# A change to a kernel

A Trainium2 kernel in Tile for eight cores. Each change is traced through the code before it is run; then its result is given, and at the end why.

## The inputs

From the reference program:

~~~python
kernel_name = 'mk_seq_preln_d1_jaxref_r8_5135a7'
~~~

The reference program's inputs, by name, type and shape, before any split over the cores:

~~~text
L0_attn_x: bfloat16 [32, 256, 128]
L0_attn_Wq: bfloat16 [128, 1024]
L0_attn_bq: bfloat16 [1024]
L0_attn_Wk: bfloat16 [128, 1024]
L0_attn_bk: bfloat16 [1024]
L0_attn_Wv: bfloat16 [128, 1024]
L0_attn_bv: bfloat16 [1024]
L0_attn_Wo: bfloat16 [1024, 128]
L0_attn_bo: bfloat16 [128]
L0_ffn_w_gate: bfloat16 [352, 128]
L0_ffn_w_up: bfloat16 [352, 128]
L0_ffn_w_down: bfloat16 [128, 352]
~~~

## The kernel

This version passes the check below. Parts that the changes do not touch are left out, as marked.

~~~python
import contextlib
from concourse import bass, mybir
from concourse.kernels.custom_comms.operand import get_peer_info
from concourse.libnrt import PhysicalAddress
from concourse.replica_groups import logical_to_physical_core_id
F32 = mybir.dt.float32
BF = mybir.dt.bfloat16
FP16 = mybir.dt.float16
U16 = mybir.dt.uint16
ALU = mybir.AluOpType
ACTF = mybir.ActivationFunctionType
AX = mybir.AxisListType
OFF = 1.0 / 16.0
EPS = 1e-5
NB = 4
WS = 16.0
D = 128
HD = 1024
I = 352
NBLK_I = I // 16
NSEND = 8
NSCYC = 0.46
LEAD = 9000.0
GROUPS = [(0, 0, 2), (1, 0, 2), (2, 0, 2), (3, 0, 1), (3, 1, 1)]
NLAST = 2
LAT = {"PE": 0, "DVE": 127, "ACT": 120, "POOL": 110, "SP": 0, "DMA": 0}
XLAT = 195
class Plan:
    def __init__(self):
        self.ops, self.writers, self.lead = [], {}, 0.0
    def op(self, eng, dur, fn, r=(), w=(), alloc=None, free=(), at=0):
        k = len(self.ops)
        deps = sorted({d for key in r for d in self.writers[key]})
        for key in w:
            self.writers.setdefault(key, []).append(k)
        self.ops.append(dict(eng=eng, dur=dur, fn=fn, deps=deps, alloc=alloc, free=free, at=at, lead=self.lead))
    def schedule(self, nbanks):
        ops = self.ops
        n = len(ops)
        lat = lambda a, b: LAT[a["eng"]] if a["eng"] == b["eng"] else XLAT
        succ = [[] for _ in range(n)]
        for k, o in enumerate(ops):
            for d in o["deps"]:
                succ[d].append(k)
        tail = [0.0] * n
        for k in reversed(range(n)):
            o = ops[k]
            tail[k] = o["dur"] + max((tail[j] + lat(o, ops[j]) for j in succ[k]), default=0)
        left = [len(o["deps"]) for o in ops]
        ready = [o["at"] for o in ops]
        pool = {k for k in range(n) if left[k] == 0}
        clock, banks, owner, order = {}, [0.0] * nbanks, {}, []
        while pool:
            best = None
            for k in pool:
                o = ops[k]
                t = max(ready[k], clock.get(o["eng"], 0))
                if o["alloc"]:
                    free = [x for x in banks if x is not None]
                    if not free:
                        continue
                    t = max(t, min(free))
                key = (t, -tail[k] - o["lead"], k)
                if best is None or key < best:
                    best = key
            t, _, k = best
            o = ops[k]
            pool.discard(k)
            if o["alloc"]:
                i = min((x, i) for i, x in enumerate(banks) if x is not None)[1]
                banks[i] = None
                owner[o["alloc"]] = i
                o["bank"] = i
            end = t + o["dur"]
            clock[o["eng"]] = end
            for key in o["free"]:
                banks[owner[key]] = end + XLAT
            order.append((t, len(order), k))
            for j in succ[k]:
                left[j] -= 1
                ready[j] = max(ready[j], end + lat(o, ops[j]))
                if left[j] == 0:
                    pool.add(j)
        assert len(order) == n
        self.span = max(clock.values())
        return [k for _, _, k in sorted(order)]
KCH = [(0, 128), (128, 128), (256, 96)]
def input_shard_spec():
    return {"L0_attn_x": (("core_a", "core_b", "hbm"), None, None)}
def kernel(tc, ins, outs):
    nc = tc.nc
    with contextlib.ExitStack() as stack:
        cp = stack.enter_context(tc.tile_pool(name="const", bufs=1))
        banks = [
            stack.enter_context(tc.tile_pool(name="ps%d" % i, bufs=1, space=bass.MemoryType.PSUM)) for i in range(8)
        ]
        every = [cp.tile([128, 7, g[2] * D], BF, name="every%d" % i) for i, g in enumerate(GROUPS)]
        cc = stack.enter_context(
            tc.collective(replica_groups=[list(range(8))], shared_outs=[e[:] for e in every], sems=len(GROUPS))
        )
        stack.enter_context(tc.manual_schedule())
        body(tc, ins, outs, cp, banks, every, cc)
def body(tc, ins, outs, cp, banks, every, cc):
    nc = tc.nc
    out = outs[0]
    x_in = ins["L0_attn_x"]
    P = Plan()
    op = P.op
    T = {}
    def sb(key, shape, dt=F32):
        T[key] = cp.tile(shape, dt, name=key)
        return T[key]
    sil = cp.tile([128, 1], F32, name="sil")
    nc.vector.memset(sil[:], 0.0)
    nc.scalar.activation(sil[:], sil[:], ACTF.Silu)
    wz = cp.tile([128, 512], BF, name="wz")
    nc.vector.memset(wz[:], 0.0)
    ident = cp.tile([128, 128], F32, name="ident")
# ... lines 119 to 121 left out
        pattern=[[-1, 128]], channel_multiplier=1,
    )
    cmat = cp.tile([128, 128], BF, name="cmat")
    nc.vector.tensor_scalar(out=cmat[:], in0=ident[:], scalar1=-1.0 / 128, scalar2=None, op0=ALU.add)
    identb = cp.tile([128, 128], BF, name="identb")
    nc.vector.tensor_copy(identb[:], ident[:])
    identh = cp.tile([128, 128], FP16, name="identh")
    nc.vector.tensor_copy(identh[:], ident[:])
    i8 = cp.tile([8, 8], BF, name="i8")
# ... lines 131 to 133 left out
    orow = cp.tile([1, 128], BF, name="orow")
    nc.vector.memset(orow[:], 1.0 / (128 * OFF))
    onesb = cp.tile([1, 128], BF, name="onesb")
    nc.vector.memset(onesb[:], 1.0)
    mhalf = cp.tile([128, 16], F32, name="mhalf")
    nc.gpsimd.memset(mhalf[:], -0.5)
    x_sb = cp.tile([128, NB, 2, D], BF, name="x_sb")
    wk = cp.tile([D, HD], BF, name="wk")
    wv = cp.tile([D, HD], BF, name="wv")
    wq = cp.tile([D, HD], BF, name="wq")
    wo = cp.tile([128, 8, D], BF, name="wo")
    brow = cp.tile([1, 2, HD], BF, name="brow")
    bq8 = cp.tile([8, D], BF, name="bq8")
    bo1 = cp.tile([1, D], BF, name="bo1")
    wgu = cp.tile([128, 6, D], BF, name="wgu")
    wd = cp.tile([D, I], BF, name="wd")
    xr = x_in.rearrange("b (p t) d -> p b t d", p=128)
    nc.sync.dma_start(out=x_sb[:], in_=xr)
    nc.scalar.dma_start(out=wk[:], in_=ins["L0_attn_Wk"][:, :])
    nc.sync.dma_start(out=brow[:, 0, :], in_=ins["L0_attn_bk"][None, :])
    nc.scalar.dma_start(out=wv[:], in_=ins["L0_attn_Wv"][:, :])
    nc.sync.dma_start(out=brow[:, 1, :], in_=ins["L0_attn_bv"][None, :])
    nc.scalar.dma_start(out=wo[:], in_=ins["L0_attn_Wo"].rearrange("(c p) o -> p c o", p=128))
    nc.sync.dma_start(out=wq[:], in_=ins["L0_attn_Wq"][:, :])
    nc.sync.dma_start(out=bq8[:], in_=ins["L0_attn_bq"].rearrange("(c p) -> c p", c=8))
    nc.sync.dma_start(out=bo1[:], in_=ins["L0_attn_bo"][None, :])
    for j, n in enumerate(("w_gate", "w_up")):
        w = ins["L0_ffn_" + n]
        nc.sync.dma_start(
            out=wgu[:, 3 * j : 3 * j + 2, :], in_=w[0:256, :].rearrange("(c p) d -> p c d", p=128)
        )
        nc.sync.dma_start(out=wgu[0:96, 3 * j + 2, :], in_=w[256:352, :])
    nc.sync.dma_start(out=wd[:], in_=ins["L0_ffn_w_down"][:, :])
    for c in (2, 5):
        nc.gpsimd.memset(wgu[96:128, c, :], 0.0)
    def bank(key, shape, dt=F32):
        def make(o):
            T[key] = banks[o["bank"]].tile(shape, dt, name="bank")
        return make
    def pe(cycles, fn, r, w, alloc=None, shape=None, dt=F32, free=()):
        if alloc:
            mk = bank(alloc, shape, dt)
            def run(o):
                mk(o)
                fn()
            op("PE", cycles * NSCYC, run, r, w, alloc=alloc, free=free)
        else:
            op("PE", cycles * NSCYC, lambda o: fn(), r, w, free=free)
    def act(dur, fn, r, w, free=()):
        op("ACT", dur, lambda o: fn(), r, w, free=free)
    def dve(dur, fn, r, w, free=()):
        op("DVE", dur, lambda o: fn(), r, w, free=free)
    def pool(dur, fn, r, w, free=()):
        op("POOL", dur, lambda o: fn(), r, w, free=free)
    for key, at in (
        ("x", 2750), ("wk", 3600), ("bk", 3650), ("wv", 4500), ("bv", 4550), ("wo", 5900), ("wq", 6700),
        ("bq", 6800), ("bo", 6900), ("wgu", 7600), ("wd", 7900), ("cm", 2200),
    ):
        op("DMA", 0, lambda o: None, w=(key,), at=at)
    def warm():
        w = T["warm"]
        for _ in range(8):
            nc.tensor.matmul(w[:], wz[:, 0:128], wz[:], start=True, stop=True)
    pe(7600, warm, (), ("warm",), alloc="warm", shape=[128, 512], free=("warm",))
    wkh = cp.tile([D, HD], FP16, name="wkh")
    wkl = cp.tile([D, HD], FP16, name="wkl")
    wvh = cp.tile([128, 8, D], FP16, name="wvh")
    wvl = cp.tile([128, 8, D], FP16, name="wvl")
    bqc = cp.tile([128, 8], F32, name="bqc")
    wqT = cp.tile([128, 8, D], F32, name="wqT")
    bm = cp.tile([128, 16, D], F32, name="bm")
    bm2 = bm[:].rearrange("c (i r) o -> c i r o", r=2)
    bob = cp.tile([128, D], F32, name="bob")
    def prep_wk(hf):
        sl = slice(hf * 512, hf * 512 + 512)
        k = "pwk%d" % hf
        def mm():
            nc.tensor.matmul(T[k][:], cmat[:], wk[:, sl], start=True, stop=False)
            nc.tensor.matmul(T[k][:], orow[:], brow[:, 0, sl], start=False, stop=True)
        pe(1024, mm, ("wk", "bk", "cm"), (k,), alloc=k, shape=[128, 512])
        act(478, lambda: nc.scalar.mul(wkh[:, sl], T[k][:], WS), (k,), ("wkh%d" % hf,))
        dve(
            602,
            lambda: nc.vector.scalar_tensor_tensor(
                out=wkl[:, sl], in0=T[k][:], scalar=WS, in1=wkh[:, sl], op0=ALU.mult, op1=ALU.subtract
            ),
            (k, "wkh%d" % hf), ("wkl%d" % hf,), free=(k,),
        )
    def prep_wv(hf):
        hs = slice(hf * 4, hf * 4 + 4)
        k = "pwv%d" % hf
        def mm():
            for c in range(4):
                cs = slice((hf * 4 + c) * 128, (hf * 4 + c) * 128 + 128)
                nc.tensor.matmul(T[k][:, c, :], wv[:, cs], cmat[:], start=True, stop=False)
                nc.tensor.matmul(T[k][:, c, :], brow[:, 1, cs], orow[:], start=False, stop=True)
        pe(1024, mm, ("wv", "bv", "cm"), (k,), alloc=k, shape=[128, 4, D])
        act(478, lambda: nc.scalar.mul(wvh[:, hs, :], T[k][:], WS), (k,), ("wvh%d" % hf,))
        dve(
            602,
            lambda: nc.vector.scalar_tensor_tensor(
                out=wvl[:, hs, :], in0=T[k][:], scalar=WS, in1=wvh[:, hs, :], op0=ALU.mult, op1=ALU.subtract
            ),
            (k, "wvh%d" % hf), ("wvl%d" % hf,), free=(k,),
        )
    def prep_wq():
        def mb():
            nc.tensor.matmul(T["pbq"][:], bq8[:], i8[:], start=True, stop=True)
        pe(64, mb, ("bq", "cm"), ("pbq",), alloc="pbq", shape=[128, 8])
        dve(73, lambda: nc.vector.tensor_copy(bqc[:], T["pbq"][:]), ("pbq",), ("bqc",), free=("pbq",))
        def half(hf):
            hs = slice(hf * 4, hf * 4 + 4)
            k = "pwq%d" % hf
            def mm():
                for c in range(4):
                    cs = slice((hf * 4 + c) * 128, (hf * 4 + c) * 128 + 128)
                    nc.tensor.matmul(T[k][:, c, :], wq[:, cs], cmat[:], start=True, stop=True)
            pe(512, mm, ("wq", "cm"), (k,), alloc=k, shape=[128, 4, D])
            dve(
                602,
                lambda: nc.vector.tensor_tensor(
                    out=wqT[:, hs, :], in0=T[k][:], in1=bqc[:, hs, None].broadcast_to([128, 4, D]), op=ALU.add
                ),
                (k, "bqc"), ("wqT%d" % hf,), free=(k,),
            )
        half(0)
        half(1)
    def prep_B(q):
        sc = 0.125 / (WS * WS)
        k0, k1 = "pB%da" % q, "pB%db" % q
        op("PE", 0, lambda o: bank(k0, [128, 4, D])(o), ("wvh%d" % q,), (k0 + "0",), alloc=k0)
        def mm():
            pss = (T[k0], T[k1])
            for k in range(4):
                c = q * 4 + k
                for wt, st, sp in ((wvh, True, False), (wvl, False, True)):
                    for r in range(2):
                        rr = slice(r * 64, r * 64 + 64)
                        nc.tensor.matmul(pss[r][:, k, :], wt[rr, c, :], wo[rr, c, :], start=st, stop=sp)
        pe(1200, mm, (k0 + "0", "wvh%d" % q, "wvl%d" % q, "wo"), (k0, k1), alloc=k1, shape=[128, 4, D])
        act(478, lambda: nc.scalar.mul(bm2[:, q * 4 : q * 4 + 4, 0, :], T[k0][:], sc), (k0,), ("bm%d" % q,), free=(k0,))
        dve(
            598,
            lambda: nc.vector.tensor_scalar(
                out=bm2[:, q * 4 : q * 4 + 4, 1, :], in0=T[k1][:], scalar1=sc, scalar2=None, op0=ALU.mult
            ),
            (k1,), ("bm%d" % q,), free=(k1,),
        )
    def prep_bo():
        pe(
            128, lambda: nc.tensor.matmul(T["pbo"][:], onesb[:], bo1[:], start=True, stop=True), ("bo", "cm"),
            ("pbo",), alloc="pbo", shape=[128, D],
        )
        act(158, lambda: nc.scalar.copy(bob[:], T["pbo"][:]), ("pbo",), ("bob",), free=("pbo",))
    wguT = cp.tile([128, 2, I], FP16, name="wguT")
    wdT = cp.tile([128, 3, D], BF, name="wdT")
    def quant_w(src, wt, nseg, nb, od, nm, perm):
        n = nb * 16
        mx = sb(nm + "mx", [128, nseg, nb])
        sc = sb(nm + "sc", [128, nseg, nb])
        rs = sb(nm + "rs", [128, nseg, nb])
        v = sb(nm + "v", [128, nseg, n])
        v2 = sb(nm + "v2", [128, nseg, n])
        q = sb(nm + "q", [128, nseg, n], od)
        c = sb(nm + "c", [128, nseg, n])
        w4 = wt.rearrange("p s (b j) -> p s b j", j=16)
        dve(
            69 + 1.05 * nseg * n,
# ... lines 302 to 360 left out
    def prep_ffn_T():
        def gu(j):
            k = "pgT%d" % j
            def mm():
                for c, (s0, sz) in enumerate(KCH):
                    nc.tensor.transpose(T[k][:, s0 : s0 + sz], T["guq"][0:sz, 3 * j + c, :], identh[0:sz, 0:sz])
            pe(384, mm, ("guq%d" % (3 * j), "cm"), (k,), alloc=k, shape=[128, I], dt=FP16)
            act(
                344,
                lambda: nc.scalar.copy(
                    wguT[:, j, :].rearrange("p (j b) -> p b j", j=16), T[k][:].rearrange("p (b j) -> p b j", j=16)
                ), (k,), ("wguT",), free=(k,),
            )
        gu(0)
        gu(1)
        def mm():
            for c, (s0, sz) in enumerate(KCH):
                nc.tensor.transpose(T["pdT"][0:sz, c, :], T["dnq"][:, 0, s0 : s0 + sz], identb[:])
        pe(384, mm, ("dnq0", "cm"), ("pdT",), alloc="pdT", shape=[128, 3, D], dt=BF)
        def ev():
            nc.scalar.copy(wdT[:, 0:2, :], T["pdT"][:, 0:2, :])
            nc.scalar.copy(wdT[0:96, 2, :], T["pdT"][0:96, 2, :])
        act(422, ev, ("pdT",), ("wdT",), free=("pdT",))
    mv1 = cp.tile([128, NB * 2, 2], F32, name="mv1")
    st1 = cp.tile([128, NB * 2, 6], F32, name="st1")
    rstd1 = cp.tile([128, NB * 2], F32, name="rstd1")
    nb1 = cp.tile([128, NB * 2], F32, name="nb1")
    xs = x_sb[:].rearrange("p b t d -> p (b t) d")
    def ln1(b0, b1):
        sl = slice(b0 * 2, b1 * 2)
        n = (b1 - b0) * 2
        def stats():
            for i in range(b0 * 2, b1 * 2):
                nc.vector.bn_stats(out=st1[:, i, :], in_=xs[:, i, :])
            for i in range(b0 * 2, b1 * 2):
                nc.vector.bn_aggr(out=mv1[:, i, :], in_=st1[:, i, :])
        dve(277 * n, stats, ("x",), ("mv1%d" % b0,))
        def rs():
            nc.gpsimd.tensor_scalar(out=rstd1[:, sl], in0=mv1[:, sl, 1], scalar1=EPS, scalar2=None, op0=ALU.add)
            nc.gpsimd.tensor_tensor(out=rstd1[:, sl], in0=rstd1[:, sl], in1=mhalf[:, sl], op=ALU.pow)
        pool(630 + 160 * n, rs, ("mv1%d" % b0,), ("rstd1%d" % b0,))
        def nb():
            nc.vector.scalar_tensor_tensor(
                out=nb1[:, sl], in0=mv1[:, sl, 0], scalar=-1.0, in1=rstd1[:, sl], op0=ALU.mult, op1=ALU.mult
            )
            nc.vector.tensor_scalar(out=nb1[:, sl], in0=nb1[:, sl], scalar1=OFF, scalar2=None, op0=ALU.add)
        dve(280, nb, ("rstd1%d" % b0,), ["nb%d" % b for b in range(b0, b1)])
    def pre(b):
        B = str(b)
        xt = sb("xt" + B, [128, 2, D])
        xT = sb("xT" + B, [128, 2, D])
        gh = sb("gh" + B, [128, D], FP16)
        gl = sb("gl" + B, [128, D], FP16)
        for t in range(2):
            i = b * 2 + t
            act(
                387,
                lambda t=t, i=i: nc.scalar.activation(
                    xt[:, t, :], x_sb[:, b, t, :], ACTF.Identity, bias=nb1[:, i : i + 1], scale=rstd1[:, i : i + 1]
                ), ("nb" + B,), ("xt" + B,),
            )
        def gram():
            for t in range(2):
                nc.tensor.matmul(T["pG" + B][:], xt[:, t, :], xt[:, t, :], start=(t == 0), stop=(t == 1))
        pe(1024, gram, ("xt" + B,), ("pG" + B,), alloc="pG" + B, shape=[128, D])
        act(158, lambda: nc.scalar.copy(gh[:], T["pG" + B][:]), ("pG" + B,), ("gh" + B,))
        dve(
            202, lambda: nc.vector.tensor_tensor(out=gl[:], in0=T["pG" + B][:], in1=gh[:], op=ALU.subtract),
            ("pG" + B, "gh" + B), ("gl" + B,), free=("pG" + B,),
        )
        def tr():
            for t in range(2):
                nc.tensor.transpose(T["pX" + B][:, t, :], xt[:, t, :], ident[:])
        pe(1024, tr, ("xt" + B, "cm"), ("pX" + B,), alloc="pX" + B, shape=[128, 2, D])
        act(264, lambda: nc.scalar.copy(xT[:], T["pX" + B][:]), ("pX" + B,), ("xT" + B,), free=("pX" + B,))
        xb = sb("xb" + B, [128, 2, D])
        pool(
            623,
            lambda: nc.gpsimd.tensor_tensor(
                out=xb[:], in0=x_sb[:, b], in1=bob[:, None, :].broadcast_to([128, 2, D]), op=ALU.add
            ), ("bob", "x"), ("xb" + B,),
        )
    def attn(b):
        B = str(b)
        gh, gl = T["gh" + B], T["gl" + B]
        u = [sb("u%d_" % hf + B, [128, 512]) for hf in range(2)]
        z = [sb("z%d_" % hf + B, [128, 4, D]) for hf in range(2)]
        m = sb("m" + B, [128, D])
        def stU(hf):
            k = "pU%d_" % hf + B
            sl = slice(hf * 512, hf * 512 + 512)
            def mm():
                nc.tensor.matmul(T[k][:], gh[:], wkh[:, sl], start=True, stop=False)
                nc.tensor.matmul(T[k][:], gh[:], wkl[:, sl], start=False, stop=False)
                nc.tensor.matmul(T[k][:], gl[:], wkh[:, sl], start=False, stop=True)
            pe(1536, mm, ("gh" + B, "gl" + B, "wkh%d" % hf, "wkl%d" % hf), (k,), alloc=k, shape=[128, 512])
            act(478, lambda: nc.scalar.copy(u[hf][:], T[k][:]), (k,), ("u%d_" % hf + B,), free=(k,))
        def stZ(hf):
            k = "pZ%d_" % hf + B
            def mm():
                for i in range(8):
                    r = (i % 2) * 64
                    nc.tensor.matmul(
                        T[k][r : r + 64, i // 2, :], u[hf][:, i * 64 : i * 64 + 64], bm[:, hf * 8 + i, :],
                        start=True, stop=True,
                    )
            pe(2300, mm, ("u%d_" % hf + B, "bm%d" % hf), (k,), alloc=k, shape=[128, 4, D])
            act(478, lambda: nc.scalar.copy(z[hf][:], T[k][:]), (k,), ("z%d_" % hf + B,), free=(k,))
        def stM(hf):
            k = "pM" + B
            def mm():
                for i in range(4):
                    c = hf * 4 + i
                    nc.tensor.matmul(T[k][:], wqT[:, c, :], z[hf][:, i, :], start=(c == 0), stop=(c == 7))
            r = ("z%d_" % hf + B, "wqT%d" % hf)
            if hf == 0:
                pe(2048, mm, r, (k + "0",), alloc=k, shape=[128, D])
            else:
                pe(2048, mm, r + (k + "0",), (k,))
        stU(0)
        stU(1)
        stZ(0)
        stZ(1)
        stM(0)
        stM(1)
        act(158, lambda: nc.scalar.copy(m[:], T["pM" + B][:]), ("pM" + B,), ("m" + B,), free=("pM" + B,))
    orr = out.rearrange("(r b) (p t) d -> b t p r d", r=8, p=128)
    def ffn(g, b, t0, nt, last):
        B, G = str(b), "_%d" % g
        ts = slice(t0, t0 + nt)
        xT, m, xb = T["xT" + B], T["m" + B], T["xb" + B]
        el, vl = (dve, nc.vector) if last else (pool, nc.gpsimd)
        epool = lambda n: (69 + 1.05 * n) if last else (60 + 2.2 * n)
        W = nt * D
        x2 = sb("x2" + G, [128, nt, D])
        def mmA():
            for t in range(nt):
                nc.tensor.matmul(T["pA" + G][:, t, :], xT[:, t0 + t, :], m[:], start=True, stop=True)
        pe(512 * nt, mmA, ("xT" + B, "m" + B), ("pA" + G,), alloc="pA" + G, shape=[128, nt, D])
        dve(
            69 + 1.05 * W,
            lambda: nc.vector.tensor_tensor(out=x2[:], in0=T["pA" + G][:], in1=xb[:, ts], op=ALU.add),
            ("pA" + G, "xb" + B), ("x2" + G,), free=("pA" + G,),
        )
        st2 = sb("st2" + G, [128, nt, 6])
        mv2 = sb("mv2" + G, [128, nt, 2])
        def stats():
            for t in range(nt):
                nc.vector.bn_stats(out=st2[:, t, :], in_=x2[:, t, :])
            for t in range(nt):
                nc.vector.bn_aggr(out=mv2[:, t, :], in_=st2[:, t, :])
        dve(277 * nt + 60, stats, ("x2" + G,), ("mv2" + G,))
        rstd2 = sb("rstd2" + G, [128, nt])
        def rst():
            nc.gpsimd.tensor_scalar(out=rstd2[:], in0=mv2[:, :, 1], scalar1=EPS, scalar2=None, op0=ALU.add)
            nc.gpsimd.tensor_tensor(out=rstd2[:], in0=rstd2[:], in1=mhalf[:, 0:nt], op=ALU.pow)
        pool(630 + 160 * nt, rst, ("mv2" + G,), ("rstd2" + G,))
        xc = sb("xc" + G, [128, nt, D])
        dve(
# ... lines 520 to 536 left out
        sc = sb("sc" + G, [128, nt, 8])
# ... lines 538 to 545 left out
        dve(
            77, lambda: nc.vector.tensor_scalar(out=sc[:], in0=s0[:], scalar1=1e-12, scalar2=None, op0=ALU.max),
            ("s0" + G,), ("sc" + G,),
        )
        dve(69 + 6.25 * nb, lambda: nc.vector.reciprocal(r0[:], sc[:]), ("sc" + G,), ("r0" + G,))
        dve(
            85, lambda: nc.vector.tensor_tensor(out=rs[:], in0=r0[:], in1=rbc, op=ALU.mult), ("r0" + G,), ("rs" + G,)
        )
        xn = sb("xn" + G, [128, nt, D])
        el(
            epool(W), lambda: vl.tensor_tensor(out=f4(xn), in0=f4(xc), in1=bb(rs), op=ALU.mult), ("rs" + G,),
            ("xn" + G,),
        )
        c_ = sb("c_" + G, [128, nt, D])
        act(93 + 0.83 * W, lambda: nc.scalar.activation(c_[:], xn[:], ACTF.Abs, scale=2.0**22), ("xn" + G,), ("c_" + G,))
        t1 = sb("t1" + G, [128, nt, D])
        t2 = sb("t2" + G, [128, nt, D])
        dve(
            69 + 1.05 * W,
            lambda: nc.vector.scalar_tensor_tensor(
                out=t1[:], in0=c_[:], scalar=1.5 * 2.0**22, in1=xn[:], op0=ALU.max, op1=ALU.add
            ), ("c_" + G,), ("t1" + G,),
        )
        dve(
            69 + 1.05 * W,
            lambda: nc.vector.scalar_tensor_tensor(
                out=t2[:], in0=c_[:], scalar=1.5 * 2.0**22, in1=t1[:], op0=ALU.max, op1=ALU.subtract, reverse1=True
            ), ("t1" + G,), ("t2" + G,),
        )
        xq = sb("xq" + G, [128, nt, D], FP16)
        el(
            epool(W), lambda: vl.tensor_tensor(out=f4(xq), in0=f4(t2), in1=bb(sc), op=ALU.mult), ("t2" + G,),
            ("xq" + G,),
        )
        def mmT():
            for t in range(nt):
                nc.tensor.transpose(T["pQ" + G][:, t, :], xq[:, t, :], identh[:])
# ... lines 583 to 606 left out
        dve(
            69 + 1.05 * nt * I,
            lambda: nc.vector.tensor_reduce(
                out=hmx[:], in_=h[:].rearrange("p t (j b) -> p t b j", j=16), axis=AX.X, op=ALU.max,
                apply_absolute_value=True,
            ), ("h" + G,), ("hmx" + G,),
        )
        hsc = sb("hsc" + G, [128, nt, NBLK_I])
        dve(
            92,
            lambda: nc.vector.tensor_scalar(
                out=hsc[:], in0=hmx[:], scalar1=2.0**14 / 6, scalar2=1e-12 * 2.0**14, op0=ALU.mult, op1=ALU.max
            ), ("hmx" + G,), ("hsc" + G,),
        )
        hrs = sb("hrs" + G, [128, nt, NBLK_I])
        dve(69 + 6.25 * nbi, lambda: nc.vector.reciprocal(hrs[:], hsc[:]), ("hsc" + G,), ("hrs" + G,))
        hsb = sb("hsb" + G, [128, nt, NBLK_I], BF)
        pool(120, lambda: nc.gpsimd.tensor_copy(hsb[:], hsc[:]), ("hsc" + G,), ("hsb" + G,))
        hv = sb("hv" + G, [128, nt, I], FP16)
        ht = sb("ht" + G, [128, nt, I], FP16)
        hb = sb("hb" + G, [128, nt, I], FP16)
        hq = sb("hq" + G, [128, nt, I], BF)
        bc = lambda a: a[:, :, None, :].broadcast_to([128, nt, 16, NBLK_I])
        v4 = lambda a: a[:].rearrange("p t (j b) -> p t j b", j=16)
        for t in range(nt):
            el(
                epool(I), lambda t=t: vl.tensor_tensor(out=v4(hv)[:, t], in0=v4(h)[:, t], in1=bc(hrs)[:, t], op=ALU.mult),
                ("hrs" + G,), ("hv" + G,),
            )
        dve(
            69 + 0.26 * nt * I,
            lambda: nc.vector.tensor_scalar(
                out=ht[:].bitcast(U16), in0=hv[:].bitcast(U16), scalar1=256.0, scalar2=None, op0=ALU.add
            ), ("hv" + G,), ("ht" + G,),
        )
        dve(
            69 + 0.26 * nt * I,
            lambda: nc.vector.tensor_scalar(
                out=hb[:].bitcast(U16), in0=ht[:].bitcast(U16), scalar1=0xFE00, scalar2=None, op0=ALU.bitwise_and
            ), ("ht" + G,), ("hb" + G,),
        )
# ... lines 648 to 652 left out
        def mmH():
            for t in range(nt):
                for c, (c0, sz) in enumerate(KCH):
                    nc.tensor.transpose(T["pH" + G][0:sz, t, c, :], hq[:, t, c0 : c0 + sz], identb[:])
        pe(400 * nt, mmH, ("hq" + G,), ("pH" + G,), alloc="pH" + G, shape=[128, nt, 3, D], dt=BF)
        hT = sb("hT" + G, [128, nt, 3, D], BF)
        act(
            50 + 213 * nt, lambda: nc.scalar.copy(hT[:, :, 0:2, :], T["pH" + G][:, :, 0:2, :]), ("pH" + G,),
            ("hT" + G,),
        )
        act(
            50 + 107 * nt, lambda: nc.scalar.copy(hT[0:96, :, 2, :], T["pH" + G][0:96, :, 2, :]), ("pH" + G,),
            ("hT" + G,), free=("pH" + G,),
        )
        def mmD():
            for t in range(nt):
                for c, (c0, sz) in enumerate(KCH):
                    nc.tensor.matmul(
                        T["pD" + G][:, t, :], hT[0:sz, t, c, :], wdT[0:sz, c, :], start=(c == 0), stop=(c == 2)
                    )
        pe(400 * nt, mmD, ("hT" + G, "wdT"), ("pD" + G,), alloc="pD" + G, shape=[128, nt, D])
        mine = sb("mine" + G, [128, nt, D], BF)
        dve(
            69 + 1.05 * W,
            lambda: nc.vector.tensor_tensor(out=mine[:], in0=T["pD" + G][:], in1=x2[:], op=ALU.add),
            ("pD" + G,), ("mine" + G,), free=("pD" + G,),
        )
        dst = (lambda r: orr[b, t0, :, r, :]) if nt == 1 else (
            lambda r: out.rearrange("(r b) (p t) d -> b p r (t d)", r=8, p=128)[b, :, r, :]
        )
        def send():
            flat = mine[:].rearrange("p t d -> p (t d)")
            nc.sync.dma_start(out=dst(0), in_=flat)
            for arm in tc.SwitchCoreId([mybir.EngineType.Pool, mybir.EngineType.SP]):
                rank = arm.logical % 8
                if rank == 0:
                    cc.wait_entry_barrier(synchronizes=[every[g][:]])
                    cc.wait_inc(cc.sems[g], 7 * NSEND, acquire=[every[g][:]])
                    nc.sync.dma_start(out=dst(slice(1, 8)), in_=every[g][:])
                else:
                    phys = logical_to_physical_core_id(arm.logical - rank, arm.node_id_4)
                    peer = get_peer_info(arm.pa, PhysicalAddress.from_phys(phys, node_id=arm.pa.node_id))
                    mask, n = 0, 0
                    for e in range(16):
                        bit = 1 << ((e + 4) % 16)
                        if n < NSEND and peer.peer_dma_mask & bit:
                            mask, n = mask | bit, n + 1
                    cc.remote_dma(
                        every[g][:, rank - 1, :], flat, remote_sem=cc.sems[g],
                        pid=peer.peer_pid, routing_id=peer.peer_routing_id, dma_engine_mask=mask,
                    )
        op("POOL", 300, lambda o: send(), ("mine" + G,), ())
    ln1(0, 1)
    ln1(1, NB)
    prep_bo()
    for b in range(NB):
        P.lead = (NB - 1 - b) * LEAD
        pre(b)
    P.lead = (NB - 1) * LEAD
    prep_wk(0)
    prep_wk(1)
    prep_wv(0)
    prep_wv(1)
    prep_B(0)
    prep_B(1)
    prep_wq()
    quant_w("wgu", wgu[:], 6, 8, FP16, "gu", False)
    quant_w("wd", wd[:, None, :], 1, NBLK_I, BF, "dn", True)
    prep_ffn_T()
    for b in range(NB):
        P.lead = (NB - 1 - b) * LEAD
        attn(b)
    for g, (b, t0, nt) in enumerate(GROUPS):
        P.lead = (NB - 1 - b) * LEAD
        ffn(g, b, t0, nt, g >= len(GROUPS) - NLAST)
    for k in P.schedule(8):
        o = P.ops[k]
        o["fn"](o)
~~~

## The check

Each version is built for the chip and then run in the instruction-level simulator with its race detector on. The run must end, and the outputs must be finite and agree with the reference within bounds. A version can fail by a data race, a semaphore race, a deadlock, NaN or inf, wrong values, a read of memory that it has not written, or a refusal by the build. The simulator fills memory that was never written with NaN and refuses most reads of bytes that still belong to an earlier tile. Tile gives a tile its slot at its first write; tiles of one tag take their slots in the order in which the code first writes them, while other ready work may be reordered; a deadlock over slots is found when the kernel is built.

## Change 1, to the kernel above

~~~diff
--- before.py
+++ after.py
@@ -94,9 +94,9 @@
         banks = [
             stack.enter_context(tc.tile_pool(name="ps%d" % i, bufs=1, space=bass.MemoryType.PSUM)) for i in range(8)
         ]
-        every = [cp.tile([128, 7, g[2] * D], BF, name="every%d" % i) for i, g in enumerate(GROUPS)]
+        every = [cp.tile([128, 7, 2 * D], BF, name="every%d" % b) for b in range(NB)]
         cc = stack.enter_context(
-            tc.collective(replica_groups=[list(range(8))], shared_outs=[e[:] for e in every], sems=len(GROUPS))
+            tc.collective(replica_groups=[list(range(8))], shared_outs=[e[:] for e in every], sems=NB)
         )
         stack.enter_context(tc.manual_schedule())
         body(tc, ins, outs, cp, banks, every, cc)
@@ -155,7 +155,9 @@
     nc.sync.dma_start(out=brow[:, 1, :], in_=ins["L0_attn_bv"][None, :])
     nc.scalar.dma_start(out=wo[:], in_=ins["L0_attn_Wo"].rearrange("(c p) o -> p c o", p=128))
     nc.sync.dma_start(out=wq[:], in_=ins["L0_attn_Wq"][:, :])
-    nc.sync.dma_start(out=bq8[:], in_=ins["L0_attn_bq"].rearrange("(c p) -> c p", c=8))
+    bqv = ins["L0_attn_bq"].rearrange("(i a b e) -> i b a e", i=4, a=2, b=2)
+    for i in range(4):
+        nc.scalar.dma_start(out=bq8[2 * i : 2 * i + 2, :].rearrange("b (a e) -> b a e", a=2), in_=bqv[i])
     nc.sync.dma_start(out=bo1[:], in_=ins["L0_attn_bo"][None, :])
     for j, n in enumerate(("w_gate", "w_up")):
         w = ins["L0_ffn_" + n]
@@ -197,12 +199,9 @@
     pe(7600, warm, (), ("warm",), alloc="warm", shape=[128, 512], free=("warm",))
     wkh = cp.tile([D, HD], FP16, name="wkh")
     wkl = cp.tile([D, HD], FP16, name="wkl")
-    wvh = cp.tile([128, 8, D], FP16, name="wvh")
-    wvl = cp.tile([128, 8, D], FP16, name="wvl")
+    wvc = cp.tile([D, HD], F32, name="wvc")
     bqc = cp.tile([128, 8], F32, name="bqc")
     wqT = cp.tile([128, 8, D], F32, name="wqT")
-    bm = cp.tile([128, 16, D], F32, name="bm")
-    bm2 = bm[:].rearrange("c (i r) o -> c i r o", r=2)
     bob = cp.tile([128, D], F32, name="bob")
     def prep_wk(hf):
         sl = slice(hf * 512, hf * 512 + 512)
@@ -220,22 +219,17 @@
             (k, "wkh%d" % hf), ("wkl%d" % hf,), free=(k,),
         )
     def prep_wv(hf):
-        hs = slice(hf * 4, hf * 4 + 4)
+        sl = slice(hf * 512, hf * 512 + 512)
         k = "pwv%d" % hf
         def mm():
-            for c in range(4):
-                cs = slice((hf * 4 + c) * 128, (hf * 4 + c) * 128 + 128)
-                nc.tensor.matmul(T[k][:, c, :], wv[:, cs], cmat[:], start=True, stop=False)
-                nc.tensor.matmul(T[k][:, c, :], brow[:, 1, cs], orow[:], start=False, stop=True)
-        pe(1024, mm, ("wv", "bv", "cm"), (k,), alloc=k, shape=[128, 4, D])
-        act(478, lambda: nc.scalar.mul(wvh[:, hs, :], T[k][:], WS), (k,), ("wvh%d" % hf,))
-        dve(
-            602,
-            lambda: nc.vector.scalar_tensor_tensor(
-                out=wvl[:, hs, :], in0=T[k][:], scalar=WS, in1=wvh[:, hs, :], op0=ALU.mult, op1=ALU.subtract
-            ),
-            (k, "wvh%d" % hf), ("wvl%d" % hf,), free=(k,),
-        )
+            nc.tensor.matmul(T[k][:], cmat[:], wv[:, sl], start=True, stop=False)
+            nc.tensor.matmul(T[k][:], orow[:], brow[:, 1, sl], start=False, stop=True)
+        pe(1024, mm, ("wv", "bv", "cm"), (k,), alloc=k, shape=[128, 512])
+        if hf == 0:
+            act(478, lambda: nc.scalar.copy(wvc[:, sl], T[k][:]), (k,), ("wvc0",), free=(k,))
+        else:
+            dve(598, lambda: nc.vector.tensor_copy(wvc[:, sl], T[k][:]), (k,), ("wvc1",), free=(k,))
+    wq5 = wq[:].rearrange("c (i a b e) -> c i b a e", i=4, a=2, b=2)
     def prep_wq():
         def mb():
             nc.tensor.matmul(T["pbq"][:], bq8[:], i8[:], start=True, stop=True)
@@ -246,8 +240,7 @@
             k = "pwq%d" % hf
             def mm():
                 for c in range(4):
-                    cs = slice((hf * 4 + c) * 128, (hf * 4 + c) * 128 + 128)
-                    nc.tensor.matmul(T[k][:, c, :], wq[:, cs], cmat[:], start=True, stop=True)
+                    nc.tensor.matmul(T[k][:, c, :], wq5[:, hf * 2 + c // 2, c % 2], cmat[:], start=True, stop=True)
             pe(512, mm, ("wq", "cm"), (k,), alloc=k, shape=[128, 4, D])
             dve(
                 602,
@@ -258,27 +251,6 @@
             )
         half(0)
         half(1)
-    def prep_B(q):
-        sc = 0.125 / (WS * WS)
-        k0, k1 = "pB%da" % q, "pB%db" % q
-        op("PE", 0, lambda o: bank(k0, [128, 4, D])(o), ("wvh%d" % q,), (k0 + "0",), alloc=k0)
-        def mm():
-            pss = (T[k0], T[k1])
-            for k in range(4):
-                c = q * 4 + k
-                for wt, st, sp in ((wvh, True, False), (wvl, False, True)):
-                    for r in range(2):
-                        rr = slice(r * 64, r * 64 + 64)
-                        nc.tensor.matmul(pss[r][:, k, :], wt[rr, c, :], wo[rr, c, :], start=st, stop=sp)
-        pe(1200, mm, (k0 + "0", "wvh%d" % q, "wvl%d" % q, "wo"), (k0, k1), alloc=k1, shape=[128, 4, D])
-        act(478, lambda: nc.scalar.mul(bm2[:, q * 4 : q * 4 + 4, 0, :], T[k0][:], sc), (k0,), ("bm%d" % q,), free=(k0,))
-        dve(
-            598,
-            lambda: nc.vector.tensor_scalar(
-                out=bm2[:, q * 4 : q * 4 + 4, 1, :], in0=T[k1][:], scalar1=sc, scalar2=None, op0=ALU.mult
-            ),
-            (k1,), ("bm%d" % q,), free=(k1,),
-        )
     def prep_bo():
         pe(
             128, lambda: nc.tensor.matmul(T["pbo"][:], onesb[:], bo1[:], start=True, stop=True), ("bo", "cm"),
@@ -408,7 +380,9 @@
     def pre(b):
         B = str(b)
         xt = sb("xt" + B, [128, 2, D])
-        xT = sb("xT" + B, [128, 2, D])
+        xh = sb("xh" + B, [128, 2, D], FP16)
+        xl = sb("xl" + B, [128, 2, D], FP16)
+        xT = sb("xT" + B, [128, 4, D], FP16)
         gh = sb("gh" + B, [128, D], FP16)
         gl = sb("gl" + B, [128, D], FP16)
         for t in range(2):
@@ -419,10 +393,19 @@
                     xt[:, t, :], x_sb[:, b, t, :], ACTF.Identity, bias=nb1[:, i : i + 1], scale=rstd1[:, i : i + 1]
                 ), ("nb" + B,), ("xt" + B,),
             )
+        dve(202, lambda: nc.vector.tensor_copy(xh[:], xt[:]), ("xt" + B,), ("xh" + B,))
+        el, vl, d = (dve, nc.vector, 335) if b == 0 else (pool, nc.gpsimd, 623)
+        el(
+            d, lambda: vl.tensor_tensor(out=xl[:], in0=xt[:], in1=xh[:], op=ALU.subtract), ("xt" + B, "xh" + B),
+            ("xl" + B,),
+        )
         def gram():
-            for t in range(2):
-                nc.tensor.matmul(T["pG" + B][:], xt[:, t, :], xt[:, t, :], start=(t == 0), stop=(t == 1))
-        pe(1024, gram, ("xt" + B,), ("pG" + B,), alloc="pG" + B, shape=[128, D])
+            n = 0
+            for a, c in ((xh, xh), (xh, xl), (xl, xh)):
+                for t in range(2):
+                    nc.tensor.matmul(T["pG" + B][:], a[:, t, :], c[:, t, :], start=(n == 0), stop=(n == 5))
+                    n += 1
+        pe(768, gram, ("xh" + B, "xl" + B), ("pG" + B,), alloc="pG" + B, shape=[128, D])
         act(158, lambda: nc.scalar.copy(gh[:], T["pG" + B][:]), ("pG" + B,), ("gh" + B,))
         dve(
             202, lambda: nc.vector.tensor_tensor(out=gl[:], in0=T["pG" + B][:], in1=gh[:], op=ALU.subtract),
@@ -430,9 +413,10 @@
         )
         def tr():
             for t in range(2):
-                nc.tensor.transpose(T["pX" + B][:, t, :], xt[:, t, :], ident[:])
-        pe(1024, tr, ("xt" + B, "cm"), ("pX" + B,), alloc="pX" + B, shape=[128, 2, D])
-        act(264, lambda: nc.scalar.copy(xT[:], T["pX" + B][:]), ("pX" + B,), ("xT" + B,), free=("pX" + B,))
+                nc.tensor.transpose(T["pX" + B][:, t, :], xh[:, t, :], identh[:])
+                nc.tensor.transpose(T["pX" + B][:, 2 + t, :], xl[:, t, :], identh[:])
+        pe(512, tr, ("xh" + B, "xl" + B, "cm"), ("pX" + B,), alloc="pX" + B, shape=[128, 4, D], dt=FP16)
+        act(478, lambda: nc.scalar.copy(xT[:], T["pX" + B][:]), ("pX" + B,), ("xT" + B,), free=("pX" + B,))
         xb = sb("xb" + B, [128, 2, D])
         pool(
             623,
@@ -445,7 +429,10 @@
         gh, gl = T["gh" + B], T["gl" + B]
         u = [sb("u%d_" % hf + B, [128, 512]) for hf in range(2)]
         z = [sb("z%d_" % hf + B, [128, 4, D]) for hf in range(2)]
-        m = sb("m" + B, [128, D])
+        kvh = sb("kvh" + B, [128, 8, 64], FP16)
+        kvl = sb("kvl" + B, [128, 8, 64], FP16)
+        mh = sb("mh" + B, [128, D], FP16)
+        ml = sb("ml" + B, [128, D], FP16)
         def stU(hf):
             k = "pU%d_" % hf + B
             sl = slice(hf * 512, hf * 512 + 512)
@@ -454,49 +441,89 @@
                 nc.tensor.matmul(T[k][:], gh[:], wkl[:, sl], start=False, stop=False)
                 nc.tensor.matmul(T[k][:], gl[:], wkh[:, sl], start=False, stop=True)
             pe(1536, mm, ("gh" + B, "gl" + B, "wkh%d" % hf, "wkl%d" % hf), (k,), alloc=k, shape=[128, 512])
-            act(478, lambda: nc.scalar.copy(u[hf][:], T[k][:]), (k,), ("u%d_" % hf + B,), free=(k,))
-        def stZ(hf):
-            k = "pZ%d_" % hf + B
+            act(478, lambda: nc.scalar.mul(u[hf][:], T[k][:], 1.0 / WS), (k,), ("u%d_" % hf + B,), free=(k,))
+        kK = "pK" + B
+        def stK(hf):
             def mm():
                 for i in range(8):
-                    r = (i % 2) * 64
+                    h = hf * 8 + i
+                    r = (h % 2) * 64
                     nc.tensor.matmul(
-                        T[k][r : r + 64, i // 2, :], u[hf][:, i * 64 : i * 64 + 64], bm[:, hf * 8 + i, :],
+                        T[kK][r : r + 64, h // 2, :], wvc[:, h * 64 : h * 64 + 64], u[hf][:, i * 64 : i * 64 + 64],
                         start=True, stop=True,
                     )
-            pe(2300, mm, ("u%d_" % hf + B, "bm%d" % hf), (k,), alloc=k, shape=[128, 4, D])
-            act(478, lambda: nc.scalar.copy(z[hf][:], T[k][:]), (k,), ("z%d_" % hf + B,), free=(k,))
+            r = ("u%d_" % hf + B, "wvc%d" % hf)
+            if hf == 0:
+                pe(1100, mm, r, (kK + "0",), alloc=kK, shape=[128, 8, 64])
+            else:
+                pe(1100, mm, r + (kK + "0",), (kK,))
+        def stZ():
+            k0, k1 = "pZ0" + B, "pZ1" + B
+            op("PE", 0, lambda o: bank(k0, [128, 4, D])(o), ("kvh" + B,), (k0 + "a",), alloc=k0)
+            def mm():
+                zp = (T[k0], T[k1])
+                for i in range(4):
+                    for kv, st, sp in ((kvh, True, False), (kvl, False, True)):
+                        for a in range(2):
+                            for r in range(2):
+                                h = 4 * i + 2 * a + r
+                                rr = slice(r * 64, r * 64 + 64)
+                                nc.tensor.matmul(
+                                    zp[r][a * 64 : a * 64 + 64, i, :], kv[rr, h // 2, :], wo[rr, h // 2, :],
+                                    start=st, stop=sp,
+                                )
+            pe(1200, mm, ("kvh" + B, "kvl" + B, k0 + "a", "wo"), (k0, k1), alloc=k1, shape=[128, 4, D])
+            act(478, lambda: nc.scalar.copy(z[0][:], T[k0][:]), (k0,), ("z0_" + B,), free=(k0,))
+            act(478, lambda: nc.scalar.copy(z[1][:], T[k1][:]), (k1,), ("z1_" + B,), free=(k1,))
         def stM(hf):
             k = "pM" + B
             def mm():
                 for i in range(4):
-                    c = hf * 4 + i
-                    nc.tensor.matmul(T[k][:], wqT[:, c, :], z[hf][:, i, :], start=(c == 0), stop=(c == 7))
-            r = ("z%d_" % hf + B, "wqT%d" % hf)
+                    nc.tensor.matmul(
+                        T[k][:], wqT[:, 2 * i + hf, :], z[hf][:, i, :], start=(hf + i == 0), stop=(hf * 4 + i == 7)
+                    )
+            r = ("z%d_" % hf + B, "wqT0", "wqT1")
             if hf == 0:
                 pe(2048, mm, r, (k + "0",), alloc=k, shape=[128, D])
             else:
                 pe(2048, mm, r + (k + "0",), (k,))
         stU(0)
         stU(1)
-        stZ(0)
-        stZ(1)
+        stK(0)
+        stK(1)
+        act(
+            478, lambda: nc.scalar.mul(kvh[:], T[kK][:], 0.125), (kK,), ("kvh" + B,)
+        )
+        dve(
+            602,
+            lambda: nc.vector.scalar_tensor_tensor(
+                out=kvl[:], in0=T[kK][:], scalar=0.125, in1=kvh[:], op0=ALU.mult, op1=ALU.subtract
+            ), (kK, "kvh" + B), ("kvl" + B,), free=(kK,),
+        )
+        stZ()
         stM(0)
         stM(1)
-        act(158, lambda: nc.scalar.copy(m[:], T["pM" + B][:]), ("pM" + B,), ("m" + B,), free=("pM" + B,))
-    orr = out.rearrange("(r b) (p t) d -> b t p r d", r=8, p=128)
+        act(158, lambda: nc.scalar.copy(mh[:], T["pM" + B][:]), ("pM" + B,), ("mh" + B,))
+        dve(
+            202, lambda: nc.vector.tensor_tensor(out=ml[:], in0=T["pM" + B][:], in1=mh[:], op=ALU.subtract),
+            ("pM" + B, "mh" + B), ("ml" + B,), free=("pM" + B,),
+        )
+    orr = out.rearrange("(r b) (p t) d -> b p r (t d)", r=8, p=128)
     def ffn(g, b, t0, nt, last):
         B, G = str(b), "_%d" % g
         ts = slice(t0, t0 + nt)
-        xT, m, xb = T["xT" + B], T["m" + B], T["xb" + B]
+        xT, mh, ml, xb = T["xT" + B], T["mh" + B], T["ml" + B], T["xb" + B]
         el, vl = (dve, nc.vector) if last else (pool, nc.gpsimd)
         epool = lambda n: (69 + 1.05 * n) if last else (60 + 2.2 * n)
         W = nt * D
         x2 = sb("x2" + G, [128, nt, D])
         def mmA():
             for t in range(nt):
-                nc.tensor.matmul(T["pA" + G][:, t, :], xT[:, t0 + t, :], m[:], start=True, stop=True)
-        pe(512 * nt, mmA, ("xT" + B, "m" + B), ("pA" + G,), alloc="pA" + G, shape=[128, nt, D])
+                o = T["pA" + G][:, t, :]
+                nc.tensor.matmul(o, xT[:, t0 + t, :], mh[:], start=True, stop=False)
+                nc.tensor.matmul(o, xT[:, 2 + t0 + t, :], mh[:], start=False, stop=False)
+                nc.tensor.matmul(o, xT[:, t0 + t, :], ml[:], start=False, stop=True)
+        pe(384 * nt, mmA, ("xT" + B, "mh" + B, "ml" + B), ("pA" + G,), alloc="pA" + G, shape=[128, nt, D])
         dve(
             69 + 1.05 * W,
             lambda: nc.vector.tensor_tensor(out=x2[:], in0=T["pA" + G][:], in1=xb[:, ts], op=ALU.add),
@@ -671,24 +698,24 @@
                         T["pD" + G][:, t, :], hT[0:sz, t, c, :], wdT[0:sz, c, :], start=(c == 0), stop=(c == 2)
                     )
         pe(400 * nt, mmD, ("hT" + G, "wdT"), ("pD" + G,), alloc="pD" + G, shape=[128, nt, D])
-        mine = sb("mine" + G, [128, nt, D], BF)
+        if "mine" + B not in T:
+            sb("mine" + B, [128, 2, D], BF)
+        mine = T["mine" + B]
         dve(
             69 + 1.05 * W,
-            lambda: nc.vector.tensor_tensor(out=mine[:], in0=T["pD" + G][:], in1=x2[:], op=ALU.add),
-            ("pD" + G,), ("mine" + G,), free=("pD" + G,),
-        )
-        dst = (lambda r: orr[b, t0, :, r, :]) if nt == 1 else (
-            lambda r: out.rearrange("(r b) (p t) d -> b p r (t d)", r=8, p=128)[b, :, r, :]
-        )
-        def send():
-            flat = mine[:].rearrange("p t d -> p (t d)")
-            nc.sync.dma_start(out=dst(0), in_=flat)
+            lambda: nc.vector.tensor_tensor(out=mine[:, ts], in0=T["pD" + G][:], in1=x2[:], op=ALU.add),
+            ("pD" + G,), ("mine" + B,), free=("pD" + G,),
+        )
+    def send(b):
+        flat = T["mine%d" % b][:].rearrange("p t d -> p (t d)")
+        def go():
+            nc.scalar.dma_start(out=orr[b, :, 0, :], in_=flat)
             for arm in tc.SwitchCoreId([mybir.EngineType.Pool, mybir.EngineType.SP]):
                 rank = arm.logical % 8
                 if rank == 0:
-                    cc.wait_entry_barrier(synchronizes=[every[g][:]])
-                    cc.wait_inc(cc.sems[g], 7 * NSEND, acquire=[every[g][:]])
-                    nc.sync.dma_start(out=dst(slice(1, 8)), in_=every[g][:])
+                    cc.wait_entry_barrier(synchronizes=[every[b][:]])
+                    cc.wait_inc(cc.sems[b], 7 * NSEND, acquire=[every[b][:]])
+                    nc.sync.dma_start(out=orr[b, :, 1:8, :], in_=every[b][:])
                 else:
                     phys = logical_to_physical_core_id(arm.logical - rank, arm.node_id_4)
                     peer = get_peer_info(arm.pa, PhysicalAddress.from_phys(phys, node_id=arm.pa.node_id))
@@ -698,12 +725,15 @@
                         if n < NSEND and peer.peer_dma_mask & bit:
                             mask, n = mask | bit, n + 1
                     cc.remote_dma(
-                        every[g][:, rank - 1, :], flat, remote_sem=cc.sems[g],
+                        every[b][:, rank - 1, :], flat, remote_sem=cc.sems[b],
                         pid=peer.peer_pid, routing_id=peer.peer_routing_id, dma_engine_mask=mask,
                     )
-        op("POOL", 300, lambda o: send(), ("mine" + G,), ())
+        op("POOL", 300, lambda o: go(), ("mine%d" % b,), ())
+    P.lead = (NB + 2) * LEAD
     ln1(0, 1)
+    P.lead = (NB - 2) * LEAD
     ln1(1, NB)
+    P.lead = (NB - 1) * LEAD
     prep_bo()
     for b in range(NB):
         P.lead = (NB - 1 - b) * LEAD
@@ -713,8 +743,6 @@
     prep_wk(1)
     prep_wv(0)
     prep_wv(1)
-    prep_B(0)
-    prep_B(1)
     prep_wq()
     quant_w("wgu", wgu[:], 6, 8, FP16, "gu", False)
     quant_w("wd", wd[:, None, :], 1, NBLK_I, BF, "dn", True)
@@ -725,6 +753,9 @@
     for g, (b, t0, nt) in enumerate(GROUPS):
         P.lead = (NB - 1 - b) * LEAD
         ffn(g, b, t0, nt, g >= len(GROUPS) - NLAST)
+    for b in range(NB):
+        P.lead = (NB - 1 - b) * LEAD
+        send(b)
     for k in P.schedule(8):
         o = P.ops[k]
         o["fn"](o)
~~~

### Trace

1. Hunks in order.
   - `every`: four tiles `[128, 7, 256]` BF named by batch; `sems=NB`.
   - `bq8`: four ACT-queue DMAs, two partitions each, heads permuted.
   - `wvh`, `wvl`, `bm` go; `wvc` `[128, 1024]` F32 comes; `prep_wv` takes the form of `prep_wk`.
   - `wq5` view becomes the stationary operand of `prep_wq`; `prep_B` goes.
   - `pre`: `xh`, `xl` FP16, `xT` `[128, 4, 128]` FP16, six-matmul gram, four transposes.
   - `attn`: `u` scaled by 1/WS; `pK`, `kvh`, `kvl`; new `stZ` over two banks; `stM` reindexed; `mh`, `ml`.
   - `ffn`: three-term `mmA`; one `mine` per batch; `send(b)` separate, with its local store on ACT.
   - Leads altered; `prep_B` calls removed; send loop at the end.

2. Collective buffers. Old bytes per partition: three of 7·256·2 = 3584 and two of 1792, 14336 in all. New: four of 3584, 14336. `cc.sems[b]` with b in 0..3 fits `sems=NB`. Each batch gets seven remote DMAs from ranks 1..7, each with a mask of `NSEND` = 8 bits, into `every[b][:, rank - 1, :]`, shape `[128, 256]`, matching `flat` of `mine` `[128, 2, 128]`. Rank 0 waits for `7 * NSEND` = 56. That is the count that nt=2 groups used in the passing code, and no semaphore serves two batches.

3. Head permutation. `bqv` maps `(i a b e) -> i b a e`, so bq8 row 2i+b holds heads 4i+b and 4i+2+b. For i=0: row 0 is heads 0 and 2, row 1 heads 1 and 3. For i=3: rows 6 and 7 hold 12,14 and 13,15. All eight rows are written before `pbq` reads them; Tile tracks those writes. The DMA's partitions stay in dim 0, and its later dims stay inside a row.
   `prep_wq` writes slot hf·4+c from `wq5[:, hf * 2 + c // 2, c % 2]`: slot 0 is (0,0), slot 3 is (1,1), slot 7 is (3,1). So slot = 2i+b, the same as the bq8 row, and `bqc[:, hs, None]` adds the matching bias.

4. Is the stationary view legal? `wq5[:, i, b]` is `[128, 2, 64]` with a step of 128 between the pairs: partition from dim 0, element steps after it, 128 columns in all. The Trainium skill's SBUF page describes operands as one start address with step/count pairs, up to a 4-D layout, so this form is expressible; output `T[k][:, c, :]` has 128 partitions for 128 columns. What the builder checks about a 3-D stationary view is not printed; some doubt stays, no failing line.

5. `wvc`. `cmat` is symmetric, so `cmat.T @ wv` centres over d, and `orow.T @ brow[:, 1, sl]` adds bv/8 to each of 128 rows; with xt rows summing to 128/16 = 8 that yields bv. Shape `[128, 512]` F32 is 2 KiB, one bank. One group: start on the first matmul, none on the second. Half 0 leaves through ACT, half 1 through DVE, each freeing its own bank.

6. Scales. `wkh` carries 16, and `u` is now multiplied by 1/16. `wvc` carries none, `kvh` multiplies by 0.125. Before: 16·16·0.125/256 = 0.125. Equal.

7. `pre`. `xh` is read after ACT's `xt`; `xl` reads both and is written by DVE for b=0 and GpSimd otherwise, SBUF only, so the PSUM ban does not touch it. Gram runs n=0..5, start at 0, stop at 5: hh + hl + lh, dropping only about 2^-22 relative. Transposes go FP16 to FP16 into `pX` `[128, 4, 128]`, 1024 bytes, in slots t and 2+t. All four slots are written before the copy.

8. `stK`. For h=0: output rows 0..63, column block 0; h=1: rows 64..127, block 0; h=15: rows 64..127, block 7. Each is start and stop, so clearing bits over the bank cannot spoil a partial sum. `pK` is 8·64·4 = 2048 bytes. The value is wv_hᵀ G wk_h, with v rows on partitions and e as columns. `kvh` depends on key `kK`, which only the second `stK` writes, so ACT does not meet TensorE in that bank. `kvl` waits for `kvh`, so DVE follows ACT.

9. `stZ`: do two row tiles share a bank? Row tile r reads partitions 64r and writes `zp[r]`, two tiles in two banks, which is the separation that the skill's PSUM page asks for. Does a start clear an open group? For i=0 the order is kvh (a0r0, a0r1, a1r0, a1r1), then kvl in the same order. Between a0r0's start and its accumulate, bank 0 sees only a=1, quadrants 2 and 3. At i=1 the starts clear bits only under finished columns; i=3 likewise. No partial sum is lost. Indices: h = 4i+2a+r, h//2 = 2i+a, and wo rows of head h sit at partitions 64(h%2), chunk h//2; h%2 = r. Correct.

10. `stM` pairs `wqT[:, 2 * i + hf, :]` (heads 4i+hf, 4i+2+hf as a=0,1) with `z[hf][:, i, :]`, rows a·64+e of head 4i+2a+hf. They agree. Start when hf+i==0 only; stop at hf=1, i=3. Eight products in one group.

11. Bank deadlock? `pK` is held while `u1` needs `pU1`; `pZ0` is held while `pZ1` is sought. Per batch at most one of those is stuck at once: `pZ0` is allocated only after `kvh`, when `pU1` is finished. Four batches hold four such banks of eight, and `pG`, `pX`, `pU` and `pM` free without any further allocation. The gate_up lines of `ffn` are left out; a batch there has ended its attention. The zero-length `pZ0` op creates the tile before any later tile of that bank, since its bank returns only through `free=(k0,)`.

12. `mmA`: xh·mh + xl·mh + xh·ml, start on the first only, per t; t=1's start clears bits after t=0 is complete. FP16 on both sides. `ml` reads PSUM after `mh`.

13. `mine`: for b=3, groups 3 and 4 write `mine[:, 0:1]` and `mine[:, 1:2]`. `send(3)` reads key `mine3`, whose writers are both ops, as sends are added after every `ffn`. `orr` is `b p r (t d)`; `orr[b, :, 0, :]` is `[128, 256]`, and 1:8 gives `[128, 7, 256]`. The peers never wait for rank 0's data, so its blocking wait closes no cycle. The ACT store runs under Tile's own tracking of `mine`.

14. Names: the printed code has no remaining reader of `wvh`, `bm2` or `m`. Keys `wvc0`, `wqT0`, `wqT1` and `wo` are registered before `attn`. Space: −8192 for `wvh`/`wvl`/`bm`/`wvc`, +4096 for `xh`/`xl`, +8192 for `kvh`/`kvl`, net +4096 bytes per partition; the total cannot be formed, because quant_w and gate_up are partly left out.

15. Weighing. No fault is found. The riskiest access is `stZ`'s four-way tiling; `zp[r][a * 64 : a * 64 + 64, i, :]`, with a separate bank for each r, closes it. Residual doubt is the strided stationary view and 4 KiB more SBUF. A pass is expected.

Verdict before the run: it passes the check (chance of passing: 85 in 100).

### Result

The version was refused by the build.

~~~text
AssertionError: matmul: the stationary operand (lhsT) lowers to [[1024, 128], [128, 2], [1, 64]], which must be a [K, M] pattern with exactly one free dimension (got 3 dims including the partition dim); slice or rearrange lhsT so its free dims merge (the compiler back end: "RHS AP can only have one free dimension")
~~~

## Trying a fix

The message rejects a stationary operand lowering to [[1024, 128], [128, 2], [1, 64]]. Row length 1024 and 128 partitions are those of `wq`; [128, 2] and [1, 64] are the a and e dims that remain of `wq5[:, hf * 2 + c // 2, c % 2]`. They cannot merge, since b lies between them: two runs of 64 columns start 128 apart. The change's `wq5` matmul in `prep_wq` set this off; trace step 4 had only doubted it. A repair here should keep slot 2i+b holding heads 4i+b and 4i+2+b, with one free dim per stationary operand. One 64-column matmul per head, output at partition a*64, does this without another buffer or a rearranged load. The other printed stationary operands, in `stK`, `stZ`, `stM` and `mmA` too, have one free dim.

~~~diff
--- before.py
+++ after.py
@@ -230,5 +230,4 @@
         else:
             dve(598, lambda: nc.vector.tensor_copy(wvc[:, sl], T[k][:]), (k,), ("wvc1",), free=(k,))
-    wq5 = wq[:].rearrange("c (i a b e) -> c i b a e", i=4, a=2, b=2)
     def prep_wq():
         def mb():
@@ -241,5 +240,10 @@
             def mm():
                 for c in range(4):
-                    nc.tensor.matmul(T[k][:, c, :], wq5[:, hf * 2 + c // 2, c % 2], cmat[:], start=True, stop=True)
+                    for a in range(2):
+                        h = 4 * (hf * 2 + c // 2) + 2 * a + c % 2
+                        nc.tensor.matmul(
+                            T[k][a * 64 : a * 64 + 64, c, :], wq[:, h * 64 : h * 64 + 64], cmat[:],
+                            start=True, stop=True,
+                        )
             pe(512, mm, ("wq", "cm"), (k,), alloc=k, shape=[128, 4, D])
             dve(
~~~

Each stationary operand is now one contiguous run of 64 columns. The eight matmuls per half cover all 128 partitions of four slots; none accumulates, so a start spoils nothing. The output form at partition 64 matches the passing version's `stZ`. Plan costs and dependencies stay equal, so the bank order that `P.schedule` already completed is unchanged. The risk lies in what this refusal hid: `stK`, `stZ` and 4096 more bytes per partition. A pass is likely. Chance of passing: 82 in 100.

The patched version was refused by the build.

~~~text
ValueError: Not enough space for pool "const" with 209.15625 kb per partition, max_allocated=0 in MemoryType.SB. There was 207.8740234375 kb per partition left
Pool allocated at kernel.py:93
~~~

### A second try, on top of the first

The first cause was right: the stationary refusal is gone. The space fault that it hid now shows, beyond what trace step 14 could total. Pool "const" wants 209.15625 kb per partition and 207.8740234375 were left: 1.28 kb too many. Change 1 adds 4096 bytes net: `xh`, `xl` (+4096 over four batches) and `kvh`, `kvl` (+8192), against 8192 saved on `wvh`, `wvl`, `bm` less `wvc`. Without them 205.15625 fits. A repair must free over 1.28 kb, for instance from storage already dead. `u[hf]` and `z[hf]` are both F32, 2048 bytes, in one batch. `stK` reads both `u` before key `kK` exists; `kvh`, `stZ` and the copies into `z` follow. So `z` can be a view of `u`, with no dtype change and no edge against the plan's order.

~~~diff
--- before.py
+++ after.py
@@ -433,5 +433,5 @@
         gh, gl = T["gh" + B], T["gl" + B]
         u = [sb("u%d_" % hf + B, [128, 512]) for hf in range(2)]
-        z = [sb("z%d_" % hf + B, [128, 4, D]) for hf in range(2)]
+        z = [a[:].rearrange("c (i o) -> c i o", i=4) for a in u]
         kvh = sb("kvh" + B, [128, 8, 64], FP16)
         kvl = sb("kvl" + B, [128, 8, 64], FP16)
~~~

Two tiles of 2048 bytes go in each of four batches: 16 kb, leaving 193.15625 kb, under the limit. Every `z` write comes after both `stK` calls in emission order through `kK`, `kvh` and `pZ0`/`pZ1`, and Tile orders it behind TensorE's reads of the same bytes. The emission of all instructions had apparently ended before this refusal. What stays untested is the rest of the build, slots included, and the run itself: races, and the values of `stK`, `stZ` and the sends. Chance of passing: 82 in 100.

The patched version passed the check.

The run confirms that both refusals are cured: the pass covers both patches together, in the simulator, and the patched version was not run on a chip. The view of `u` as `z` adds no order beyond what `kK` and `kvh` already force. It gives up separate storage for `z`, and `prep_wq` takes sixteen matmuls in place of eight. More space could come from `xt`, whose last printed read is the subtraction into `xl`.

## Why change 1 failed

Two build rules decide the case. By the first message, a matmul's stationary operand may have only one free dimension; the old `wq[:, cs]` met that as one run of 128 columns. By the second, the whole "const" pool has to fit in the partition space left; the Trainium skill's SBUF page gives about 208 KiB of a partition as usable once the descriptor scratch is taken off. The old kernel fitted because it needed 4096 bytes less.

On a chip. The build refuses this version, so no program exists and nothing reaches a chip.

On a chip. The build refuses this version, so no program exists and nothing reaches a chip.

The trace in hindsight. Step 4 went wrong. It derived the right shape, "`[128, 2, 64]` with a step of 128 between the pairs", then leaned on the general 4-D operand layout and closed with "no failing line". A step of 128 against a run of 64 already showed that the two dims cannot merge; the limit of one free dim was the missing fact.

Step 14's sum, +4096 bytes per partition, holds, and so does its remark that the total cannot be formed. Step 15 still counted that growth as mere residual doubt, and it was a second refusal. With the total unknown, storage already dead, such as `u` by the time `z` is written, was the place to look.

Step 13 is false on one point: `cc.wait_inc(cc.sems[b], 7 * NSEND, acquire=[every[b][:]])` is not a "blocking wait". By default it only declares the count, and rank 0's later read of `every[b]` is what waits. The count of 56 in step 2 stands.

To carry over. When a change passes a strided or rearranged view as a matmul's lhsT, as here to permute heads, write out its step/count pairs: this builder requires the free dims to merge into one, so a pair such as [128, 2], [1, 64] is refused. When a change adds tiles and the pool's total is unknown, treat every added byte as a possible second refusal.
